# Transformer block: causal attention, selective state-space scan, top-2 mixture of experts

A Trainium2 kernel in raw Bass, and a series of changes to it. Each change is traced through the code, then its result is given.

The kernel runs five hand-written instruction streams (SP, Pool, ACT, DVE, PE) that are ordered by counting semaphores. Setup projects the context into the scan's inputs, transposes the four attention weights into `wT` and computes `delta` and `du` for two halves of the four batches. The main loop takes eight steps per batch, two states each: ACT writes the decays `dA`, PE broadcasts rows of B into `psB`, DVE multiplies and scans into a ring of three `states` slots, Pool multiplies by C, and PE sums into `psY`. Attention for the same batch is interleaved through the `psS`, `psT` and `psO` banks. After the loop, rows are routed to their top two experts, gathered, multiplied, scattered and normalised.

## The inputs

The reference program's inputs, by name, type and shape:

~~~text
x: float32 [4, 256, 256]
ctx_1024: float32 [4, 256, 128]
L0_attn_Wq: float32 [256, 256]
L0_attn_Wk: float32 [256, 256]
L0_attn_Wv: float32 [256, 256]
L0_attn_Wo: float32 [256, 256]
L0_xattn_in_proj_w: float32 [256, 128]
L0_xattn_conv_w: float32 [256, 4]
L0_xattn_conv_b: float32 [256]
L0_xattn_x_proj_w: float32 [40, 256]
L0_xattn_dt_proj_w: float32 [256, 8]
L0_xattn_dt_proj_b: float32 [256]
L0_xattn_A_log: float32 [256, 16]
L0_xattn_D: float32 [256]
L0_ffn_w_router: float32 [256, 8]
L0_ffn_w_gate: float32 [8, 256, 512]
L0_ffn_w_up: float32 [8, 256, 512]
L0_ffn_w_down: float32 [8, 512, 256]
~~~

## The kernel

This version passes the check below. Parts that the changes do not touch are left out, as marked.

~~~python
from contextlib import ExitStack
import concourse.bass as bass
from concourse import mybir
F32 = mybir.dt.float32
F32R = mybir.dt.float32r
BF16 = mybir.dt.bfloat16
U32 = mybir.dt.uint32
I32 = mybir.dt.int32
ALU = mybir.AluOpType
ACT = mybir.ActivationFunctionType
AX_X = mybir.AxisListType.X
P = 128
LN_EPS = 1e-5
MASKED = -1e38
GATE_MULT = 0.5
DOWN_MULT = 0.25
BANK = 512
class Chain:
    def __init__(self, engine, semaphore):
        self.engine, self.semaphore, self.base, self.n = engine, semaphore, 0, 0
    def at(self, base):
        self.base, self.n = base, 0
    def link(self, ins):
        self.n += 1
        ins.then_inc(self.semaphore, 1)
        self.engine.wait_ge(self.semaphore, self.base + self.n)
def carve(tensor, at, *shape):
    n = 1
    for s in shape:
        n *= s
    view = tensor[:, at:at + n]
    if len(shape) > 1:
        names = "abcde"[: len(shape)]
        view = view.rearrange(f"p ({' '.join(names)}) -> p {' '.join(names)}", **dict(zip(names, shape)))
    return view, at + n
# ... lines 36 to 56 left out
):
    B, S, HID = x.shape
    DM = ctx_in.shape[2]
    DI, DC = conv_w.shape
    DS = A_log.shape[1]
    DR = dt_proj_w.shape[1]
    NE, _, INTER = w_gate.shape
    HEADS = 16
    HD = HID // HEADS
    QC = S // P
    FC = HID // P
    NT = B * QC
    T = B * S
    HALVES = DI // P
    IC = INTER // P
    SCORE = P + S
    SCALE = float(HD) ** -0.5
    BC = 2 * DS
    NP = DS // 2
    STEPS = B * NP
    TH = T // BANK
    BH = B // TH
    GROUPS = 4
    GH = HEADS // GROUPS
    TOPK = 2
    PICKS = TOPK * NT
    SLOTS = TOPK * T // P + NE - 1
    EXPERT = 3 * FC * INTER
    EARLY = 5
    SPARE = SLOTS * P
    DA, ST, CR, PR, PT = 3, 3, 4, 8, 4
    assert DM == P and DI == S == HID and QC == FC == HALVES == 2 and HD == 16 and BC == 32 and TH == 2
    with ExitStack() as stack:
        def sb(name, shape, dt=F32):
            return stack.enter_context(nc.sbuf_tensor(name, shape, dt))
        def sem(name):
            return stack.enter_context(nc.semaphore(name))
        def wide(view):
            return view.rearrange("p (o n) -> p o n", o=1)
        x2_rows = nc.dram_tensor("x2_rows", [T, HID], F32)
        z_out = nc.dram_tensor("z_out", [SPARE + TOPK * T, HID], F32)
        c_dram = nc.dram_tensor("c_dram", [DS, T], F32)
# ... lines 99 to 149 left out
        def gate_up_of(e, i):
            return experts[:, e, i * FC * INTER:(i + 1) * FC * INTER].rearrange("p o (k n) -> p (o k) n", k=FC)
        def down_of(e):
            return experts[:, e, 2 * FC * INTER:].rearrange("p o (k n) -> p (o k) n", k=IC)
# ... lines 154 to 182 left out
        XG, YG = 3, 3
# ... lines 184 to 222 left out
        psS = stack.enter_context(nc.psum_tensor("psS", [P, 4, BANK], F32))
        psB = stack.enter_context(nc.psum_tensor("psB", [P, BANK], F32))
        psY = stack.enter_context(nc.psum_tensor("psY", [P, BANK], F32))
        psT = stack.enter_context(nc.psum_tensor("psT", [P, BANK], F32))
        psO = stack.enter_context(nc.psum_tensor("psO", [P, BANK], F32))
        def y_bank(s):
            return (psO if s % 2 else psY)[:, 0:HID]
        def pick(r):
            return rows32_b[:, r:r + 1].broadcast_to([3 * BC, P])
        def two(bank):
            return bank.rearrange("p (k n) -> p k n", k=2)
        def head_of(G, r):
            g = G % GROUPS
            return 8 * (g // 2) + 2 * r + g % 2
        def slot_of(t, q):
            return (2 * t + q) % 3
        def o_columns(t, q):
            at = slot_of(t, q) * 8 * (HD + 1)
            return psO[:, at:at + 8 * (HD + 1)].rearrange("p (h d) -> p h d", d=HD + 1)
        names = ("ld_ctx ld_win ld_ssm ld_small ld_attn ld_expert stored consts consts_b zeroed wk_rdy winT_ps winT_rdy "
                 "ctxT_ps ctxT_rdy ssmT_ps ssmT_rdy conv_ps u_rdy xdbl_ps half_rdy dt_rdy bc_hi_rdy bc_rest_rdy bc_rdy "
                 "c_stored delta_ps abs_rdy exp1_rdy log_rdy z_rdy du_rdy A_rdy D_rdy pick_rdy mask_rdy ones_rdy wT_ps wT_rdy "
                 "b_ps b_used dA_rdy scanned hC_rdy y_ps gated_rdy gatedT_ps "
                 "xT_ps xT_rdy q_ps k_ps v_ps q_rdy k_rdy v_rdy score_ps max_rdy prob_rdy probT_ps psT_taken pv_ps norm_rdy "
                 "oT_ps attn_ps res_rdy var_rdy rstd_rdy x1_rdy tanh_rdy x2_rdy x2_kept x2T_ps logit_ps "
                 "shifted lexp_rdy picks_rdy rank_ps in_slot_rdy in_tile_rdy marks_act marks_pool rows_ps rows_rdy "
                 "slots_rdy xgT_ps xgT_rdy gate_ps up_ps silu_rdy h_rdy hgT_ps hgT_rdy down_ps y_rdy final_rdy "
                 "dve_chain pool_chain act_chain").split()
        (ld_ctx, ld_win, ld_ssm, ld_small, ld_attn, ld_expert, stored, consts, consts_b, zeroed, wk_rdy, winT_ps, winT_rdy,
         ctxT_ps, ctxT_rdy, ssmT_ps, ssmT_rdy, conv_ps, u_rdy, xdbl_ps, half_rdy, dt_rdy, bc_hi_rdy, bc_rest_rdy, bc_rdy,
         c_stored, delta_ps, abs_rdy, exp1_rdy, log_rdy, z_rdy, du_rdy, A_rdy, D_rdy, pick_rdy, mask_rdy, ones_rdy, wT_ps, wT_rdy,
         b_ps, b_used, dA_rdy, scanned, hC_rdy, y_ps, gated_rdy, gatedT_ps,
         xT_ps, xT_rdy, q_ps, k_ps, v_ps, q_rdy, k_rdy, v_rdy, score_ps, max_rdy, prob_rdy, probT_ps, psT_taken, pv_ps, norm_rdy,
         oT_ps, attn_ps, res_rdy, var_rdy, rstd_rdy, x1_rdy, tanh_rdy, x2_rdy, x2_kept, x2T_ps, logit_ps,
         shifted, lexp_rdy, picks_rdy, rank_ps, in_slot_rdy, in_tile_rdy, marks_act, marks_pool, rows_ps, rows_rdy,
         slots_rdy, xgT_ps, xgT_rdy, gate_ps, up_ps, silu_rdy, h_rdy, hgT_ps, hgT_rdy, down_ps, y_rdy, final_rdy,
         dve_chain, pool_chain, act_chain) = (sem(n) for n in names)
        ld_x = [sem(f"ld_x{i}") for i in range(2)]
        ld_c = [sem(f"ld_c{i}") for i in range(CR)]
        gathered = [sem(f"gathered{i}") for i in range(XG)]
        z_stored = [sem(f"z_stored{i}") for i in range(YG)]
        ld_z = [sem(f"ld_z{t}") for t in range(NT // QC)]
        block = stack.enter_context(nc.Block())
        taken = {}
        order = []
        for b in range(B + 1):
            f = b - 1
# ... lines 270 to 282 left out
        def _(sp):
# ... lines 284 to 295 left out
            def load_x(b):
                if b >= 2:
                    sp.wait_ge(res_rdy, b - 1)
                sp.dma_start(x_in[:, b % 2], x[b].rearrange("(q p) d -> p q d", p=P)).then_inc(ld_x[b % 2], 16)
# ... lines 300 to 307 left out
            def load_c(g):
                b, m = divmod(g, NP)
                if g >= CR:
                    sp.wait_ge(hC_rdy, g - CR + 1)
                rows = c_dram[2 * m:2 * m + 2, b * S:(b + 1) * S].rearrange("(o n) s -> o n s", o=1)
                sp.dma_start(c_rows[:, g % CR], rows.broadcast_to([P, 2, S])).then_inc(ld_c[g % CR], 16)
            def load_expert(e):
                for i, w in enumerate((w_gate, w_up)):
                    sp.dma_start(gate_up_of(slice(e, e + 1), i),
                                 w[e].rearrange("(k p) n -> p k n", p=P)).then_inc(ld_expert, 16)
                sp.dma_start(down_of(slice(e, e + 1)),
                             w_down[e].rearrange("(k p) n -> p k n", p=P)).then_inc(ld_expert, 16)
            def keep_x2(b):
                sp.wait_ge(x2_rdy, b + 1)
                sp.dma_start(x2_rows[:].rearrange("(t p) n -> p t n", p=P)[:, 2 * b:2 * b + QC, :],
                             x_sb[:, 2 * b:2 * b + QC, :]).then_inc(x2_kept, 16)
            for g in range(CR):
                load_c(g)
            for b in range(B):
                for m in range(NP):
# ... lines 328 to 331 left out
                    if m == 6:
                        if b == 0:
                            sp.wait_ge(du_rdy, TH)
                        for e in range(EARLY * b // B, EARLY * (b + 1) // B):
                            load_expert(e)
                if b + 2 < B:
                    load_x(b + 2)
            sp.wait_ge(y_ps, STEPS + B)
            sp.wait_ge(attn_ps, B)
            for e in range(EARLY, NE):
# ... lines 342 to 356 left out
        def _(pool):
# ... lines 358 to 375 left out
            def split_bc(th):
                cols = slice(th * BANK, (th + 1) * BANK)
                mid, low = slice(BC, 2 * BC), slice(2 * BC, 3 * BC)
                pool.wait_ge(bc_rest_rdy, th + 1)
                link(pool.tensor_copy(bc_parts[mid, cols], bc_r[mid, cols]))
                link(pool.tensor_copy(bc_parts[low, cols], bc_r[low, cols]))
                pool.tensor_tensor(bc_parts[low, cols], bc_r[low, cols], bc_parts[low, cols],
                                   ALU.subtract).then_inc(bc_rdy, 1)
                pool.wait_ge(bc_rdy, th + 1)
            pool.wait_ge(zeroed, 2 + DA)
            pool.wait_ge(ones_rdy, 1)
            for th in range(TH):
                split_bc(th)
            def inverse_deviation(k, n):
                pool.wait_ge(var_rdy, k + 1)
                pool.tensor_tensor(rstd[:, n], rstd[:, n], exponent[:], ALU.pow).then_inc(rstd_rdy, 1)
            def multiply_c(g):
                pool.wait_ge(ld_c[g % CR], 16 * (g // CR + 1))
                pool.wait_ge(scanned, g + 1)
                pool.tensor_tensor(states[:, g % ST], states[:, g % ST], c_rows[:, g % CR].rearrange(
                    "p n (o s) -> p n o s", o=1).broadcast_to([P, 2, HALVES, S]), ALU.mult).then_inc(hC_rdy, 1)
            link(pool.memset(exponent[:], -0.5))
            for b in range(B):
                for m in range(NP):
                    if m == 0 and b > 0:
                        inverse_deviation(2 * (b - 1), 0)
                    multiply_c(NP * b + m)
                    if m == 3 and b > 0:
                        inverse_deviation(2 * (b - 1) + 1, 1)
                    elif m == NP - 2 and b == B - 1:
                        inverse_deviation(2 * b, 0)
                    elif m == 1 and b == 0:
                        link(pool.memset(lower[:], 1.0))
                        link(pool.affine_select(out=lower[:], in_=lower[:], compare_op=ALU.is_gt, fill=0.0, base=0,
                                                pattern=[[1, P]], channel_multiplier=-1))
                        link(pool.memset(ones_b[:], 1.0))
                        link(pool.memset(ones8[:], 1.0))
                    elif m == 2 and b == 0:
                        for row, step in ((iota_row, 1), (steps128, P), (iota8, 1)):
                            link(pool.iota(row[:], pattern=[[step, row.shape[1]]], base=0, channel_multiplier=0,
                                           allow_small_or_imprecise_dtypes=True))
                        link(pool.iota(spare_rows[:], pattern=[[P, SLOTS]], base=0, channel_multiplier=1,
                                       allow_small_or_imprecise_dtypes=True))
                        pool.iota(iota_col[:], pattern=[[0, 1]], base=0, channel_multiplier=1,
                                  allow_small_or_imprecise_dtypes=True).then_inc(consts_b, 1)
                        pool.wait_ge(consts_b, 1)
            inverse_deviation(2 * B - 1, 1)
# ... lines 423 to 425 left out
            def gather(s):
                if s >= XG:
                    pool.wait_ge(xgT_ps, s - XG + 1)
                pool.indirect_dma_start(
                    out=x_rows[:, s % XG], out_offset=None, in_=x2_rows[:],
                    in_offset=bass.IndirectOffsetOnAxis(ap=row_in[:, s:s + 1], axis=0)).then_inc(gathered[s % XG], 16)
            def scatter(s):
                pool.wait_ge(y_rdy, s + 1)
                pool.indirect_dma_start(
                    out=z_out[:], out_offset=bass.IndirectOffsetOnAxis(ap=row_out[:, s:s + 1], axis=0),
                    in_=y_rows[:, s % YG], in_offset=None).then_inc(z_stored[s % YG], 16)
# ... lines 437 to 448 left out
        def _(act):
            for th in range(TH):
                act.wait_ge(ctxT_ps, th + 1)
                act.copy(ctxT[:, BH * th:BH * (th + 1), DC - 1:],
                         psS[:, th, :].rearrange("p (b s) -> p b s", b=BH)).then_inc(ctxT_rdy, 1)
            def activate_conv(th, half):
                i = th * HALVES + half
                act.wait_ge(conv_ps, i + 1)
                act.wait_ge(ld_small, 16 * 4)
                act.activation(u_sb[:, BH * th:BH * (th + 1), half, :], psS[:, i, :].rearrange("p (b s) -> p b s", b=BH),
                               ACT.Silu, bias=vec_sb[:, 0, half:half + 1]).then_inc(u_rdy, 1)
            def take_xdbl(th):
                cols = slice(th * BANK, (th + 1) * BANK)
                bank = psO if th else psT
                act.wait_ge(xdbl_ps, th + 1)
                if th == 0:
                    act.wait_ge(zeroed, 2)
                act.copy(dt_lo[0:DR, cols], bank[3 * BC:3 * BC + DR, :]).then_inc(dt_rdy, 1)
                act.wait_ge(bc_rest_rdy, th + 1)
                act.mul(bc_half[0:BC, cols], bank[0:BC, :], 0.5).then_inc(half_rdy, 1)
            def take_wT(i):
                act.wait_ge(wT_ps, i + 1)
                act.copy(wT[:, i], two(psB[:] if i == 1 else psY[:])).then_inc(wT_rdy, 1)
            def softplus_parts(th):
                for half in range(HALVES):
                    i = th * HALVES + half
                    act.wait_ge(delta_ps, i + 1)
                    act.activation(e_abs[:, th, half], psS[:, i, :], ACT.Abs).then_inc(abs_rdy, 1)
                act.wait_ge(abs_rdy, HALVES * (th + 1))
                act.activation(e_abs[:, th], e_abs[:, th], ACT.Exp, scale=-1.0).then_inc(act_chain, 1)
                act.wait_ge(act_chain, th + 1)
                act.activation(e_one[:, th], e_abs[:, th], ACT.Identity, bias=1.0).then_inc(exp1_rdy, 1)
                act.activation(e_log[:, th], e_abs[:, th], ACT.Ln, bias=1.0).then_inc(log_rdy, 1)
            for half in range(HALVES):
                activate_conv(0, half)
            take_wT(0)
            take_xdbl(0)
            for half in range(HALVES):
                activate_conv(1, half)
            take_wT(1)
            take_xdbl(1)
            softplus_parts(0)
# ... lines 491 to 494 left out
            def decay(g):
                b, m = divmod(g, NP)
                if g >= DA:
                    act.wait_ge(scanned, g - DA + 1)
                else:
                    act.wait_ge(zeroed, 2 + DA)
                for n in range(2):
                    for half in range(HALVES):
                        act.activation(dA[:, g % DA, n, half, 1:], delta[:, b, half, 1:], ACT.Exp,
                                       scale=A_sb[:, half, 2 * m + n:2 * m + n + 1]).then_inc(dA_rdy, 1)
            def take_xT(b):
                act.wait_ge(xT_ps, b + 1)
                act.copy(xT, two(psT[:] if b == 0 else psS[:, 0, :])).then_inc(xT_rdy, 1)
            def take_q(b):
                act.wait_ge(q_ps, b + 1)
                bank = psO[:] if b == 0 else psS[:, 1, :]
                for a in range(2):
                    act.mul(q_m[:, a], two(bank), hmask[:, a:a + 1]).then_inc(q_rdy, 1)
            def take_k(b):
                act.wait_ge(k_ps, b + 1)
                act.copy(k_sb[:], two(psY[:] if b == 0 else psS[:, 2, :])).then_inc(k_rdy, 1)
            def take_v(b):
                act.wait_ge(v_ps, b + 1)
                act.wait_ge(ones_rdy, 1)
                bank = two(psT[:] if b == 0 else psS[:, 3, :])
                for q in range(QC):
                    ins = act.copy(v_sb[:, q, :, 0:HD], bank[:, q].rearrange("p (h d) -> p h d", d=HD))
                ins.then_inc(v_rdy, 1)
            def exponentials(G):
                act.wait_ge(max_rdy, G + 1)
                for r in range(GH):
                    H = GH * G + r
# ... lines 527 to 531 left out
            def take_probT(G):
                for r in range(GH):
                    H = GH * G + r
                    act.wait_ge(probT_ps, H + 1)
                    if H >= PT:
                        act.wait_ge(pv_ps, H - PT + 1)
                    act.copy(probT[:, H % PT], psT[:, 0:SCORE]).then_inc(psT_taken, 1)
            def take_oT(b):
                act.wait_ge(oT_ps, b + 1)
                act.copy(hT, two(psT[:])).then_inc(psT_taken, 1)
            def half_tanh(b):
                act.wait_ge(x1_rdy, b + 1)
                act.activation(gx[:, b % 2], x1[:, b % 2], ACT.Tanh, scale=0.5).then_inc(tanh_rdy, 1)
            def take_x2T(b):
                act.wait_ge(x2T_ps, b + 1)
                act.copy(x2T[:], two(psT[:])).then_inc(psT_taken, 1)
            act.wait_ge(du_rdy, 1)
            decay(0)
            decay(1)
            softplus_parts(1)
            take_xT(0)
            act.wait_ge(pick_rdy, 2)
            take_q(0)
            take_k(0)
            take_v(0)
            for b in range(B):
                f = b - 1
                for m in range(NP):
                    g = NP * b + m
                    if g + 2 < STEPS:
                        if g + 2 == 2 * NP:
                            act.wait_ge(du_rdy, TH)
                        decay(g + 2)
                    if 1 <= m <= 4:
                        take_probT(GROUPS * b + m - 1)
                    if m < GROUPS:
                        exponentials(GROUPS * b + m)
                    if m == 0 and f >= 0:
                        half_tanh(f)
                    elif m == 5:
# ... lines 572 to 588 left out
            def take_rows(s):
                act.wait_ge(xgT_ps, s + 1)
                if s >= 2:
                    act.wait_ge(up_ps, s - 1)
                act.copy(xgT[:, s % 2], psT[:, 0:FC * P].rearrange("p (k n) -> p k n", k=FC)).then_inc(xgT_rdy, 1)
            def gate(s):
                act.wait_ge(gate_ps, s + 1)
                if s >= 2:
                    act.wait_ge(h_rdy, s - 1)
                act.activation(silu_g[:, s % 2], psS[:, s % 2, :], ACT.Silu, scale=GATE_MULT).then_inc(silu_rdy, 1)
            def take_y(s):
                act.wait_ge(down_ps, s + 1)
                if s >= YG:
                    act.wait_ge(z_stored[s % YG], 16 * (s // YG))
                act.copy(y_rows[:, s % YG], y_bank(s)).then_inc(y_rdy, 1)
            take_rows(0)
            for s in range(SLOTS):
# ... lines 606 to 612 left out
        def _(dve):
# ... lines 614 to 638 left out
            for h in range(HALVES):
                dve.tensor_scalar(diag_D[:, h], ident[:], vec_sb[:, 1, h:h + 1], 0.5, ALU.mult, ALU.mult).then_inc(D_rdy, 1)
            def take_bc(th):
                cols = slice(th * BANK, (th + 1) * BANK)
                bank = (psO if th else psT)[0:3 * BC, :]
                dve.wait_ge(xdbl_ps, th + 1)
                dve.tensor_copy(bc_parts[:, cols], bank).then_inc(bc_hi_rdy, 1)
                dve.wait_ge(bc_hi_rdy, th + 1)
                dve.tensor_tensor(bc_r[0:3 * BC, cols], bank, bc_parts[:, cols], ALU.subtract).then_inc(bc_rest_rdy, 1)
            def steps(th):
                b = slice(BH * th, BH * (th + 1))
                one, log = e_one[:, th], e_log[:, th]
                dve.wait_ge(exp1_rdy, th + 1)
                link(dve.scalar_tensor_tensor(out=one, in0=one, scalar=1.0, in1=e_abs[:, th], op0=ALU.subtract,
                                              op1=ALU.subtract))
                dve.wait_ge(log_rdy, th + 1)
                link(dve.tensor_tensor(log, log, one, ALU.subtract))
                for half in range(HALVES):
                    i = th * HALVES + half
                    dve.wait_ge(delta_ps, i + 1)
                    ins = dve.scalar_tensor_tensor(
                        out=delta[:, b, half, :], in0=psS[:, i, :].rearrange("p (b s) -> p b s", b=BH), scalar=0.0,
                        in1=log[:, half].rearrange("p (b s) -> p b s", b=BH), op0=ALU.max, op1=ALU.add)
                link(ins)
                dve.tensor_tensor(du[:, b], delta[:, b], u_sb[:, b], ALU.mult).then_inc(du_rdy, 1)
            take_bc(0)
            take_bc(1)
            for i in (2, 3):
                dve.wait_ge(wT_ps, i + 1)
                dve.tensor_copy(wT[:, i], two(psY[:])).then_inc(wT_rdy, 1)
            steps(0)
            def multiply_b(g):
                b, m = divmod(g, NP)
                if m == 0 and b % BH == 0:
                    dve.wait_ge(du_rdy, b // BH + 1)
                dve.wait_ge(b_ps, g + 1)
                dve.tensor_tensor(
                    dBu[:, g % 2], du[:, b:b + 1].broadcast_to([P, 2, HALVES, S]),
                    psB[:].rearrange("p (n o s) -> p n o s", n=2, o=1).broadcast_to([P, 2, HALVES, S]),
                    ALU.mult).then_inc(b_used, 1)
            def scan(g):
                dve.wait_ge(b_used, g + 1)
                dve.wait_ge(dA_rdy, 4 * g + 4)
                if g >= ST:
                    dve.wait_ge(y_ps, g - ST + 1 + (g - ST) // NP)
                dve.tensor_tensor_scan(
                    states[:, g % ST].rearrange("p n h s -> p (n h s)"), dA[:, g % DA].rearrange("p n h s -> p (n h s)"),
                    dBu[:, g % 2].rearrange("p n h s -> p (n h s)"), 0.0, ALU.mult, ALU.add).then_inc(scanned, 1)
            def maxima(G):
                dve.wait_ge(score_ps, G + 1)
                dve.tensor_reduce(negmax[:, G % 2, 0], psS[:, :, 0:P], AX_X, ALU.max, negate=True)
                dve.tensor_reduce(negmax[:, G % 2, 1], psS[:, :, P:SCORE], AX_X, ALU.max, negate=True).then_inc(max_rdy, 1)
            def normalise(b, t):
                dve.wait_ge(pv_ps, GROUPS * GH * b + 2 * GH * (t + 1))
# ... lines 693 to 700 left out
            def norm_stats(src, n=0):
                for q in range(QC):
                    dve.bn_stats(stats[:, q], src(q))
                dve.drain()
                for q in range(QC):
                    ins = dve.bn_aggr(mv[:, n, q], stats[:, q])
                link(ins)
                dve.tensor_scalar(rstd[:, n], mv[:, n, :, 1], LN_EPS, None, ALU.add).then_inc(var_rdy, 1)
            def norm_apply(k, src, n=0):
                dve.wait_ge(rstd_rdy, k + 1)
                for q in range(QC):
                    ins = dve.tensor_scalar(src(q), src(q), mv[:, n, q, 0:1], rstd[:, n, q:q + 1], ALU.subtract, ALU.mult)
                return ins
            def x1_of(b):
                return lambda q: x1[:, b % 2, q]
            def tiles(t):
                return lambda q: x_sb[:, 2 * t + q]
            def residual(b):
                dve.wait_ge(attn_ps, b + 1)
                dve.tensor_tensor(x1[:, b % 2], two(psS[:, 0, :]), x_in[:, b % 2], ALU.add).then_inc(res_rdy, 1)
                dve.wait_ge(res_rdy, b + 1)
                norm_stats(x1_of(b), 0)
            def gating(b):
                dve.wait_ge(tanh_rdy, b + 1)
                link(dve.scalar_tensor_tensor(out=gx[:, b % 2], in0=gx[:, b % 2], scalar=1.0, in1=x1[:, b % 2],
                                              op0=ALU.add, op1=ALU.mult))
            def gate_output(b):
                dve.wait_ge(y_ps, (NP + 1) * (b + 1))
                dve.tensor_tensor(gated[:], two(psY[:]), gx[:, b % 2], ALU.mult).then_inc(gated_rdy, 1)
            def add_gated(b):
                dve.wait_ge(gatedT_ps, b + 1)
                dve.tensor_tensor(x_sb[:, 2 * b:2 * b + 2], two(psT[:]), x1[:, b % 2], ALU.add).then_inc(psT_taken, 1)
                dve.wait_ge(psT_taken, taken["gated", b])
                norm_stats(tiles(b), 1)
            def take_logits(b):
                dve.wait_ge(logit_ps, b + 1)
                dve.tensor_copy(logits[:, 2 * b:2 * b + QC, :],
                                psT[:, 0:QC * NE].rearrange("p (t e) -> p t e", t=QC)).then_inc(psT_taken, 1)
# ... lines 739 to 776 left out
            def per_expert(view):
                return view.rearrange("p (t o) -> p t o", o=1).broadcast_to([P, NT, NE])
            def router():
# ... lines 780 to 799 left out
                dve.memset(picks_b[:, NT], 0.0)
                dve.tensor_tensor(picks_b[:, 0:NT], picked[:, 0], picked[:, 1], ALU.add).then_inc(picks_rdy, 1)
            def place_rows():
                dve.wait_ge(rank_ps, 1)
# ... lines 804 to 840 left out
                link(dve.tensor_tensor(plane, plane, row_f, ALU.add))
                dve.tensor_scalar(row_in[:], plane, -float(SPARE), 0.0, ALU.add, ALU.max).then_inc(rows_rdy, 1)
                dve.tensor_tensor(row_out[:], row_f, spare_rows[:], ALU.max).then_inc(rows_rdy, 1)
            def take_hidden(s):
                dve.wait_ge(hgT_ps, s + 1)
                if s >= 2:
                    dve.wait_ge(down_ps, s - 1)
                dve.tensor_copy(hgT[:, s % 2], psB[:].rearrange("p (c n) -> p c n", c=IC)).then_inc(hgT_rdy, 1)
            def hidden(s):
                dve.wait_ge(silu_rdy, s + 1)
                dve.wait_ge(up_ps, s + 1)
                if s >= 2:
                    dve.wait_ge(hgT_ps, s - 1)
                dve.tensor_tensor(h_f[:, s % 2], silu_g[:, s % 2], psS[:, 2 + s % 2, :], ALU.mult).then_inc(h_rdy, 1)
# ... lines 855 to 870 left out
            def final_apply(t):
                norm_apply(2 * B + t, tiles(t), t % 2).then_inc(final_rdy, 2)
# ... lines 873 to 878 left out
        def _(pe):
            pe.wait_ge(consts, 1)
            pe.wait_ge(ld_ctx, 16)
            for i in range(TH):
                for j in range(4):
                    ins = pe.transpose(psS[:, i, j * P:(j + 1) * P], c_ctx[:, 4 * i + j, :], ident[:])
                ins.then_inc(ctxT_ps, 1)
            pe.wait_ge(wk_rdy, 1)
            for i in range(2):
                for j in range(4):
                    ins = pe.transpose(psS[:, 2 + i, j * P:(j + 1) * P], win_k[:, 2 * i + j // 2, j % 2], ident[:])
                ins.then_inc(winT_ps, 1)
            pe.wait_ge(ld_ssm, 48)
            for h in range(HALVES):
                n = DR + BC
                pe.transpose(psT[:, h * n:(h + 1) * n], xp_raw[0:n, h * P:(h + 1) * P], ident[0:n, 0:n])
            for h in range(HALVES):
                ins = pe.transpose(psT[0:DR + 1, DI + h * P:DI + (h + 1) * P], dtw_raw[:, h, :], ident[:])
            ins.then_inc(ssmT_ps, 1)
            def convolve(th, half):
                if th == 0 and half == 0:
                    pe.wait_ge(ctxT_rdy, 2)
                    pe.wait_ge(winT_rdy, 2)
                    pe.wait_ge(zeroed, 1)
                for k in range(DC):
                    ins = pe.matmul(psS[:, th * HALVES + half, :], winT[:, k, half * P:(half + 1) * P],
                                    ctxT[:, BH * th:BH * (th + 1), k:k + S], start=(k == 0), stop=(k == DC - 1))
                ins.then_inc(conv_ps, 1)
            def transpose_w(i):
                if i >= 2:
                    pe.wait_ge(wT_rdy, 2 * i - 3)
                bank = psB if i == 1 else psY
                for k in range(FC):
                    for c in range(FC):
                        ins = pe.transpose(bank[:, k * HID + c * P:k * HID + (c + 1) * P], w_raw[:, i, c, k * P:(k + 1) * P],
                                           ident[:])
                ins.then_inc(wT_ps, 1)
            def project_u(th):
                pe.wait_ge(u_rdy, HALVES * (th + 1))
                pe.wait_ge(ssmT_rdy, 1)
                bank = psO if th else psT
                for half in range(HALVES):
                    ins = pe.matmul(bank[0:3 * BC + DR, :], xpT[:, half, :], u_sb[:, BH * th:BH * (th + 1), half, :],
                                    start=(half == 0), stop=(half == HALVES - 1))
                ins.then_inc(xdbl_ps, 1)
            def project_dt(th):
                pe.wait_ge(dt_rdy, th + 1)
                for half in range(HALVES):
                    pe.matmul(psS[:, th * HALVES + half, :], dtwT[0:DR + 1, half * P:(half + 1) * P],
                              dt_lo[0:DR + 1, th * BANK:(th + 1) * BANK], start=True, stop=True).then_inc(delta_ps, 1)
            convolve(0, 0)
            convolve(0, 1)
# ... lines 931 to 941 left out
            def transpose_x(b):
                pe.wait_ge(ld_x[b % 2], 16 * (b // 2 + 1))
                bank = psT[:] if b == 0 else psS[:, 0, :]
                for q in range(QC):
                    for k in range(FC):
                        ins = pe.transpose(bank[:, k * S + q * P:k * S + (q + 1) * P],
                                           x_in[:, b % 2, q, k * P:(k + 1) * P], ident[:])
                ins.then_inc(xT_ps, 1)
            def project_qk(b, i, bank, done):
                pe.wait_ge(xT_rdy, b + 1)
                for c in range(FC):
                    for k in range(FC):
                        ins = pe.matmul(bank[:, c * S:(c + 1) * S], wT[:, i, k, c * P:(c + 1) * P], xT[:, k, :],
                                        start=(k == 0), stop=(k == FC - 1))
                ins.then_inc(done, 1)
            def project_v(b, bank):
                for q in range(QC):
                    for k in range(FC):
                        ins = pe.matmul(bank[:, q * HID:(q + 1) * HID], xT[:, k, q * P:(q + 1) * P], wT[:, 2, k, :],
                                        start=(k == 0), stop=(k == FC - 1))
                ins.then_inc(v_ps, 1)
            def broadcast_b(g):
                b, m = divmod(g, NP)
                if g > 0:
                    pe.wait_ge(b_used, g)
                for n in range(2):
                    ins = pe.matmul(psB[:, n * S:(n + 1) * S], pick(2 * m + n), bc_parts[:, b * S:(b + 1) * S],
                                    start=True, stop=True)
                ins.then_inc(b_ps, 1)
            def sum_states(g):
                b, m = divmod(g, NP)
                pe.wait_ge(hC_rdy, g + 1)
                if m == 0 and b > 0:
                    pe.wait_ge(gated_rdy, b)
                for n in range(2):
                    ins = pe.matmul(psY[:], ident[:], states[:, g % ST, n].rearrange("p h s -> p (h s)"),
                                    start=(m == 0 and n == 0), stop=(m == NP - 1 and n == 1), skip_group_check=True)
                ins.then_inc(y_ps, 1)
                if m == 0:
                    for half in range(HALVES):
                        ins = pe.matmul(psY[:, half * S:(half + 1) * S], diag_D[:, half], u_sb[:, b, half, :],
                                        start=False, stop=False, skip_group_check=True)
                    ins.then_inc(y_ps, 1)
            def scores(G):
                b, g = divmod(G, GROUPS)
                t, a = divmod(g, 2)
                if g == 0:
                    pe.wait_ge(q_rdy, 2 * (b + 1))
                    pe.wait_ge(k_rdy, b + 1)
                    pe.wait_ge(v_rdy, b + 1)
                    if b > 0:
                        pe.wait_ge(res_rdy, b)
                if G == 0:
                    pe.wait_ge(mask_rdy, 1)
                    pe.wait_ge(du_rdy, TH)
                for r in range(GH):
                    if g > 0:
                        pe.wait_ge(prob_rdy, GH * (G - 1) + r + 1)
                    pe.matmul(psS[:, r, 0:2 * S].rearrange("p (j n) -> p j n", n=S)[:, :, 0:P], ident_b[:],
                              mask_qk[:].rearrange("p (o n) -> p o n", o=1).broadcast_to([P, 2, P]), start=True, stop=True)
                for r in range(GH):
                    rows = slice(32 * r, 32 * r + 32)
                    pe.matmul(psS[:, r, 0:P], q_m[rows, a, t, 0:P], k_sb[rows, t, 0:P], start=False, stop=True,
                              skip_group_check=True)
                for r in range(GH):
# ... lines 1007 to 1010 left out
            def take_turn(use):
                if taken[use] > 1:
                    pe.wait_ge(psT_taken, taken[use] - 1)
            def transpose_probs(H):
                pe.wait_ge(prob_rdy, H + 1)
                take_turn(("prob", H))
                for j in range(3):
                    ins = pe.transpose(psT[:, j * P:(j + 1) * P], probs_q[:, H % PR, j * P:(j + 1) * P], ident[:])
                ins.then_inc(probT_ps, 1)
            def weigh_values(H):
# ... lines 1021 to 1033 left out
                pe.matmul(out1, pr[:, P:S], v_sb[:, 0, h, :], start=True, stop=False)
                pe.matmul(out1, pr[:, S:SCORE], v_sb[:, 1, h, :], start=False, stop=True).then_inc(pv_ps, 1)
            def attend(G):
                for r in range(GH):
                    transpose_probs(GH * G + r)
                    if r > 0:
                        weigh_values(GH * G + r - 1)
                weigh_values(GH * G + GH - 1)
            def transpose_o(b):
                pe.wait_ge(norm_rdy, 2 * b + 2)
                take_turn(("oT", b))
                for t in range(FC):
                    for q in range(QC):
                        ins = pe.transpose(psT[:, t * S + q * P:t * S + (q + 1) * P], o_sb[:, q, t * P:(t + 1) * P], ident[:])
                ins.then_inc(oT_ps, 1)
# ... lines 1049 to 1059 left out
            def transpose_gated(b):
                pe.wait_ge(gated_rdy, b + 1)
                take_turn(("gated", b))
                for q in range(QC):
                    for k in range(HALVES):
                        ins = pe.transpose(psT[:, q * HID + k * P:q * HID + (k + 1) * P],
                                           gated[:, k, q * P:(q + 1) * P], ident[:])
                ins.then_inc(gatedT_ps, 1)
            def transpose_x2(b):
                pe.wait_ge(x2_rdy, b + 1)
                take_turn(("x2T", b))
                for q in range(QC):
                    for k in range(FC):
                        ins = pe.transpose(psT[:, k * S + q * P:k * S + (q + 1) * P],
                                           x_sb[:, 2 * b + q, k * P:(k + 1) * P], ident[:])
                ins.then_inc(x2T_ps, 1)
            def route(b):
                take_turn(("logit", b))
                for q in range(QC):
                    for k in range(FC):
                        ins = pe.matmul(psT[:, q * NE:(q + 1) * NE], x2T[:, k, q * P:(q + 1) * P], wr_sb[:, k, :],
                                        start=(k == 0), stop=(k == FC - 1))
                ins.then_inc(logit_ps, 1)
            pe.wait_ge(pick_rdy, 1)
            pe.wait_ge(bc_rdy, 1)
            pe.wait_ge(wT_rdy, 2)
            broadcast_b(0)
            pe.wait_ge(dt_rdy, 2)
            pe.wait_ge(half_rdy, 2)
            pe.wait_ge(bc_rest_rdy, 2)
            transpose_x(0)
            pe.wait_ge(wT_rdy, 4)
            project_qk(0, 0, psO, q_ps)
            project_qk(0, 1, psY, k_ps)
# ... lines 1094 to 1132 left out
            def rank_picks():
                pe.wait_ge(picks_rdy, 1)
                out_ps = psB[:, 0:(NT + 1) * NE].rearrange("p (t e) -> p t e", e=NE)
                pe.matmul(out_ps, lower[:], picks_b, start=True, stop=True)
                for t in range(NT):
                    ins = pe.matmul(out_ps[:, t + 1:], ones_b[:], picks_b[:, t:t + 1].broadcast_to([P, NT - t, NE]),
                                    start=False, stop=True, skip_group_check=True)
                ins.then_inc(rank_ps, 1)
# ... lines 1141 to 1149 left out
            def expert_of(s):
                return pe.value_load(slot_expert[0:1, s:s + 1], min_val=0, max_val=NE - 1)
            def transpose_rows(s):
                pe.wait_ge(gathered[s % XG], 16 * (s // XG + 1))
                if s > 0:
                    pe.wait_ge(xgT_rdy, s)
                for k in range(FC):
                    ins = pe.transpose(psT[:, k * P:(k + 1) * P], x_rows[:, s % XG, k * P:(k + 1) * P], ident[:])
                ins.then_inc(xgT_ps, 1)
            def project(s, e, i, bank, done):
                for k in range(FC):
                    ins = pe.matmul(psS[:, bank, :], xgT[:, s % 2, k, :], gate_up_of(bass.ds(e, 1), i)[:, k, :],
                                    start=(k == 0), stop=(k == FC - 1))
                ins.then_inc(done, 1)
            def transpose_hidden(s):
                pe.wait_ge(h_rdy, s + 1)
                if s > 0:
                    pe.wait_ge(hgT_rdy, s)
                for c in range(IC):
                    ins = pe.transpose(psB[:, c * P:(c + 1) * P], h_f[:, s % 2, c * P:(c + 1) * P], ident[:])
                ins.then_inc(hgT_ps, 1)
            def down(s, e):
                pe.wait_ge(hgT_rdy, s + 1)
                if s >= 2:
                    pe.wait_ge(y_rdy, s - 1)
                for c in range(IC):
                    ins = pe.matmul(y_bank(s), hgT[:, s % 2, c, :], down_of(bass.ds(e, 1))[:, c, :], start=(c == 0),
                                    stop=(c == IC - 1))
                ins.then_inc(down_ps, 1)
# ... lines 1179 to 1200 left out
_INS = ['x', 'ctx_1024', 'L0_attn_Wq', 'L0_attn_Wk', 'L0_attn_Wv', 'L0_attn_Wo', 'L0_xattn_in_proj_w',
        'L0_xattn_conv_w', 'L0_xattn_conv_b', 'L0_xattn_x_proj_w', 'L0_xattn_dt_proj_w', 'L0_xattn_dt_proj_b',
        'L0_xattn_A_log', 'L0_xattn_D', 'L0_ffn_w_router', 'L0_ffn_w_gate', 'L0_ffn_w_up', 'L0_ffn_w_down']
_OUTS = [((4, 256, 256), 'float32')]
def kernel(**inputs):
# ... lines 1206 to 1211 left out
    for name in _INS:
        a = _np.ascontiguousarray(inputs[name])
        arrays[f"in_{name}_dram"] = a
        args.append(nc.dram_tensor(f"in_{name}_dram", a.shape, _mybir.dt.from_np(a.dtype), kind="ExternalInput").ap())
    for i, (shape, dtype) in enumerate(_OUTS):
        dt = _mybir.dt.from_np(_np.dtype(dtype))
        args.append(nc.dram_tensor(f"out_{i}_dram", shape, dt, kind="ExternalOutput").ap())
# ... lines 1219 to 1223 left out
~~~

## The check

Each version is built for the chip and then run in the instruction-level simulator with its race detector on. The run must end, and the outputs must be finite and agree with the reference within bounds. A version can fail by a data race (a PSUM bank conflict among them), a semaphore race, a deadlock, NaN or inf, wrong values, a read of memory that it has not written, or a refusal by the build. The simulator fills memory that was never written with NaN and refuses most reads of bytes that still belong to an earlier tile.

## Change 1, to the kernel above

~~~diff
--- before.py
+++ after.py
@@ -242,7 +242,7 @@
         names = ("ld_ctx ld_win ld_ssm ld_small ld_attn ld_expert stored consts consts_b zeroed wk_rdy winT_ps winT_rdy "
                  "ctxT_ps ctxT_rdy ssmT_ps ssmT_rdy conv_ps u_rdy xdbl_ps half_rdy dt_rdy bc_hi_rdy bc_rest_rdy bc_rdy "
                  "c_stored delta_ps abs_rdy exp1_rdy log_rdy z_rdy du_rdy A_rdy D_rdy pick_rdy mask_rdy ones_rdy wT_ps wT_rdy "
-                 "b_ps b_used dA_rdy scanned hC_rdy y_ps gated_rdy gatedT_ps "
+                 "b_ps b_used dA_rdy scanned pair_rdy hC_rdy y_ps gated_rdy gatedT_ps "
                  "xT_ps xT_rdy q_ps k_ps v_ps q_rdy k_rdy v_rdy score_ps max_rdy prob_rdy probT_ps psT_taken pv_ps norm_rdy "
                  "oT_ps attn_ps res_rdy var_rdy rstd_rdy x1_rdy tanh_rdy x2_rdy x2_kept x2T_ps logit_ps "
                  "shifted lexp_rdy picks_rdy rank_ps in_slot_rdy in_tile_rdy marks_act marks_pool rows_ps rows_rdy "
@@ -251,7 +251,7 @@
         (ld_ctx, ld_win, ld_ssm, ld_small, ld_attn, ld_expert, stored, consts, consts_b, zeroed, wk_rdy, winT_ps, winT_rdy,
          ctxT_ps, ctxT_rdy, ssmT_ps, ssmT_rdy, conv_ps, u_rdy, xdbl_ps, half_rdy, dt_rdy, bc_hi_rdy, bc_rest_rdy, bc_rdy,
          c_stored, delta_ps, abs_rdy, exp1_rdy, log_rdy, z_rdy, du_rdy, A_rdy, D_rdy, pick_rdy, mask_rdy, ones_rdy, wT_ps, wT_rdy,
-         b_ps, b_used, dA_rdy, scanned, hC_rdy, y_ps, gated_rdy, gatedT_ps,
+         b_ps, b_used, dA_rdy, scanned, pair_rdy, hC_rdy, y_ps, gated_rdy, gatedT_ps,
          xT_ps, xT_rdy, q_ps, k_ps, v_ps, q_rdy, k_rdy, v_rdy, score_ps, max_rdy, prob_rdy, probT_ps, psT_taken, pv_ps, norm_rdy,
          oT_ps, attn_ps, res_rdy, var_rdy, rstd_rdy, x1_rdy, tanh_rdy, x2_rdy, x2_kept, x2T_ps, logit_ps,
          shifted, lexp_rdy, picks_rdy, rank_ps, in_slot_rdy, in_tile_rdy, marks_act, marks_pool, rows_ps, rows_rdy,
@@ -394,6 +394,9 @@
                 pool.wait_ge(scanned, g + 1)
                 pool.tensor_tensor(states[:, g % ST], states[:, g % ST], c_rows[:, g % CR].rearrange(
                     "p n (o s) -> p n o s", o=1).broadcast_to([P, 2, HALVES, S]), ALU.mult).then_inc(hC_rdy, 1)
+                pool.wait_ge(hC_rdy, g + 1)
+                pool.tensor_tensor(states[:, g % ST, 0], states[:, g % ST, 0], states[:, g % ST, 1],
+                                   ALU.add).then_inc(pair_rdy, 1)
             link(pool.memset(exponent[:], -0.5))
             for b in range(B):
                 for m in range(NP):
@@ -970,13 +973,11 @@
                 ins.then_inc(b_ps, 1)
             def sum_states(g):
                 b, m = divmod(g, NP)
-                pe.wait_ge(hC_rdy, g + 1)
+                pe.wait_ge(pair_rdy, g + 1)
                 if m == 0 and b > 0:
                     pe.wait_ge(gated_rdy, b)
-                for n in range(2):
-                    ins = pe.matmul(psY[:], ident[:], states[:, g % ST, n].rearrange("p h s -> p (h s)"),
-                                    start=(m == 0 and n == 0), stop=(m == NP - 1 and n == 1), skip_group_check=True)
-                ins.then_inc(y_ps, 1)
+                pe.matmul(psY[:], ident[:], states[:, g % ST, 0].rearrange("p h s -> p (h s)"), start=(m == 0),
+                          stop=(m == NP - 1), skip_group_check=True).then_inc(y_ps, 1)
                 if m == 0:
                     for half in range(HALVES):
                         ins = pe.matmul(psY[:, half * S:(half + 1) * S], diag_D[:, half], u_sb[:, b, half, :],
~~~

Pool now adds the two halves of each `states` slot after the multiply, and PE waits on a new semaphore `pair_rdy` and feeds `psY` one matmul per step instead of two. Two things are to be checked: whether the in-place add reads `states` only after the multiply in `multiply_c` has landed, and whether `scan` is still held behind every reader of the slot it rewrites.

In `multiply_c(g)` Pool's multiply rewrites the whole slot `states[:, g % ST]` and posts `hC_rdy` on completion. The next line is `pool.wait_ge(hC_rdy, g + 1)`. Each of the g + 1 multiplies issued so far adds one, so the count is reached only when this one has landed. The add then leaves the sum of both halves in half 0. PE waits for `pair_rdy` at g + 1, so its one matmul reads the finished sum and `psY` receives each state once.

`sum_states` still posts `y_ps` once per step and once more at `m == 0`, nine per batch with `NP` = 8. The single matmul posts the number that the `n == 1` matmul posted, from a call that keeps its place in PE's stream, and the Trainium skill (TensorE: Matmul & The Clock Gate) has matmuls complete in program order. So `g - ST + 1 + (g - ST) // NP` is reached at the same call as in the kernel above. Where the slot's step has `m > 0`, that call is the one before `sum_states(g - ST)`, so the rest of the order comes from other waits; the kernel above passes, and the change leaves them as they are. Pool's multiply and add both end before the slot's own matmul starts, so whatever holds `scan` behind the slot's last matmul also holds it behind Pool's two accesses.

Verdict: it passes the check.

Result: the version passed the check.

## Change 2, to the kernel above

~~~diff
--- before.py
+++ after.py
@@ -549,6 +549,8 @@
             decay(0)
             decay(1)
             softplus_parts(1)
+            for i in (2, 3):
+                take_wT(i)
             take_xT(0)
             act.wait_ge(pick_rdy, 2)
             take_q(0)
~~~

ACT gains calls of `take_wT(2)` and `take_wT(3)` after `softplus_parts(1)`, while DVE keeps its own copies of the same two matrices. Two things are to be checked: whether `psY` still holds the transpose of matrix `i` when ACT's `take_wT(i)` reads it, and whether `wT_rdy` reaching 3 and 4 still means that the writes of `wT` its waiters rely on are finished.

`transpose_w(2)` and `transpose_w(3)` each fill all 512 columns of `psY`. DVE copies matrix 2; that third `wT_rdy` lets `transpose_w(3)` overwrite the bank. DVE then waits for `wT_ps` at 4, copies matrix 3, and only afterwards runs `steps(0)`, which posts the first `du_rdy`. ACT passes `act.wait_ge(du_rdy, 1)` ahead of `decay(0)`, so `wT_ps` is already 4 when the new calls come. `take_wT(2)` asks for 3, goes straight on, and copies the transpose of matrix 3 into `wT[:, 2]`. `psY` no longer holds matrix 2.

`wT_rdy` stands at 4 by then, two from ACT and two from DVE, so 3 and 4 still mean finished copies; the extra calls raise it to 6. They do come before PE's use: `project_qk(0, 0, psO, q_ps)` waits for `xT_rdy`, which `take_xT(0)` posts behind both extra copies in ACT's FIFO queue. `project_v` is called after that and multiplies by `wT[:, 2, k, :]`. Everything is ordered, yet the values of every batch are projected with the output matrix instead of their own, and the output is wrong.

Verdict: it gives wrong values.

Result: the version gave wrong values.

~~~text
output 0 (4, 256, 256): relative error 3.151e-01 (under 2e-2 is asked for); farthest at (1, 245, 13): 5.793148994445801 for 0.09237697720527649
~~~

## Change 3, to the kernel above

~~~diff
--- before.py
+++ after.py
@@ -242,7 +242,7 @@
         names = ("ld_ctx ld_win ld_ssm ld_small ld_attn ld_expert stored consts consts_b zeroed wk_rdy winT_ps winT_rdy "
                  "ctxT_ps ctxT_rdy ssmT_ps ssmT_rdy conv_ps u_rdy xdbl_ps half_rdy dt_rdy bc_hi_rdy bc_rest_rdy bc_rdy "
                  "c_stored delta_ps abs_rdy exp1_rdy log_rdy z_rdy du_rdy A_rdy D_rdy pick_rdy mask_rdy ones_rdy wT_ps wT_rdy "
-                 "b_ps b_used dA_rdy scanned hC_rdy y_ps gated_rdy gatedT_ps "
+                 "b_ps b_used dA_rdy scanned pair_rdy hC_rdy y_ps gated_rdy gatedT_ps "
                  "xT_ps xT_rdy q_ps k_ps v_ps q_rdy k_rdy v_rdy score_ps max_rdy prob_rdy probT_ps psT_taken pv_ps norm_rdy "
                  "oT_ps attn_ps res_rdy var_rdy rstd_rdy x1_rdy tanh_rdy x2_rdy x2_kept x2T_ps logit_ps "
                  "shifted lexp_rdy picks_rdy rank_ps in_slot_rdy in_tile_rdy marks_act marks_pool rows_ps rows_rdy "
@@ -251,7 +251,7 @@
         (ld_ctx, ld_win, ld_ssm, ld_small, ld_attn, ld_expert, stored, consts, consts_b, zeroed, wk_rdy, winT_ps, winT_rdy,
          ctxT_ps, ctxT_rdy, ssmT_ps, ssmT_rdy, conv_ps, u_rdy, xdbl_ps, half_rdy, dt_rdy, bc_hi_rdy, bc_rest_rdy, bc_rdy,
          c_stored, delta_ps, abs_rdy, exp1_rdy, log_rdy, z_rdy, du_rdy, A_rdy, D_rdy, pick_rdy, mask_rdy, ones_rdy, wT_ps, wT_rdy,
-         b_ps, b_used, dA_rdy, scanned, hC_rdy, y_ps, gated_rdy, gatedT_ps,
+         b_ps, b_used, dA_rdy, scanned, pair_rdy, hC_rdy, y_ps, gated_rdy, gatedT_ps,
          xT_ps, xT_rdy, q_ps, k_ps, v_ps, q_rdy, k_rdy, v_rdy, score_ps, max_rdy, prob_rdy, probT_ps, psT_taken, pv_ps, norm_rdy,
          oT_ps, attn_ps, res_rdy, var_rdy, rstd_rdy, x1_rdy, tanh_rdy, x2_rdy, x2_kept, x2T_ps, logit_ps,
          shifted, lexp_rdy, picks_rdy, rank_ps, in_slot_rdy, in_tile_rdy, marks_act, marks_pool, rows_ps, rows_rdy,
@@ -394,6 +394,9 @@
                 pool.wait_ge(scanned, g + 1)
                 pool.tensor_tensor(states[:, g % ST], states[:, g % ST], c_rows[:, g % CR].rearrange(
                     "p n (o s) -> p n o s", o=1).broadcast_to([P, 2, HALVES, S]), ALU.mult).then_inc(hC_rdy, 1)
+                pool.wait_ge(hC_rdy, g + 1)
+                pool.tensor_tensor(states[:, g % ST, 0], states[:, g % ST, 0], states[:, g % ST, 1],
+                                   ALU.add).then_inc(pair_rdy, 1)
             link(pool.memset(exponent[:], -0.5))
             for b in range(B):
                 for m in range(NP):
~~~

Pool gains an in-place add of the second half of each `states` slot into the first, signalled on a new semaphore `pair_rdy`, while `sum_states` is left as it was. Two things are to be checked: whether PE's reads of `states` in `sum_states` are ordered against Pool's add, and whether the matmuls into `psY` count each state exactly once.

`sum_states(g)` starts with `pe.wait_ge(hC_rdy, g + 1)`, and Pool's new add stands behind `pool.wait_ge(hC_rdy, g + 1)`. The same increment, posted by the multiply, releases both. At g = 0 a count of 1 lets Pool write the 512 values per partition of `states[:, 0, 0]` and lets PE's `n == 0` matmul read those same 512 values. The add reports on `pair_rdy`, while `hC_rdy` says only that the multiply before it has finished. PE's read of `states` is thus unordered against Pool's write, and the first matmul of step 0 is a data race. A chip is exposed to it too: the matmul can take old, new or mixed values.

The sums hold a second fault. The loop `for n in range(2)` still sends both halves into `psY`. Where the add lands first, half 0 already contains half 1, and half 1 is then added again, so the odd state counts twice. That would show only when the outputs are compared; the race detector stops the run at step 0, before any output exists.

Verdict: it fails with a data race.

Result: the version failed with a data race.

~~~text
RaceCondition: Single-core race (core 0)
READ(experts) without proper synchronization with prior op WRITE(experts) which is Pool instruction #25, but this READ is only synchronized with Pool instructions through #24.
Prior Instruction I-247 :  PL TensorTensor wait:S[hC_rdy]>=1 out=[dt.float32@experts_set+20480:[[24576, 128], [1, 512]]] in=[dt.float32@experts_set+20480:[[24576, 128], [1, 512]], dt.float32@experts_set+20992:[[24576, 128], [1, 512]]] op=AluOpType.add  update:S[pair_rdy]++1
Current Instruction I-2486 :  PE Matmult wait:S[hC_rdy]>=1 out=[dt.float32@psY_set:[[512, 128], [1, 512]]] in=[dt.float32@experts_set+20480:[[24576, 128], [1, 512]], dt.float32@ident_set:[[128, 128], [1, 128]]] start_tensor_calc=True stop_tensor_calc=False tile_size=(128, 128) tile_position=(0, 0) 
~~~
